# Relational graph attention with edge sorting, segment softmax, aggregation and normalization

A Trainium2 kernel in raw Bass, and a series of changes to it. Each change is traced through the code, then its result is given.

The kernel projects node features to query, key and value tables in DRAM and sorts all edges, plus P * NT dummy entries for the node columns, by destination. The main loop handles SB = 4 tiles of 128 sorted entries per iteration: gathers fill rings in SBUF, TensorE lifts the queries, VectorE forms scores, and all three compute engines share the softmax weights of each chunk of G = 32 tiles. LAG - 1 iterations later ScalarE scales the values and TensorE multiplies them by a one-hot matrix into PSUM banks 0 to 3, and one iteration after that VectorE adds each tile's window of node columns into `acc`. Segments that touch a chunk's first or last entry are kept apart as head and tail records and added after the loop, before the final normalization. Counting semaphores such as `s_pay`, `s_agg`, `s_acc` and `s_rec` order the engines.

## The inputs

The reference program's inputs, by name, type and shape:

~~~text
x: float32 [6250, 256]
src: int32 [100000]
dst: int32 [100000]
edge_type_5: int32 [100000]
L0_gnn_Wq: float32 [5, 256, 256]
L0_gnn_bq: float32 [5, 256]
L0_gnn_Wk: float32 [5, 256, 256]
L0_gnn_bk: float32 [5, 256]
L0_gnn_Wv: float32 [5, 256, 256]
L0_gnn_bv: float32 [5, 256]
L0_gnn_bias: float32 [256]
~~~

## The kernel

This version passes the check below. Parts that the changes do not touch are left out, as marked.

~~~python
from contextlib import ExitStack
import concourse.bass as bass
from concourse import mybir
P = 128
def gnn_kernel(nc, x, src, dst, etype, Wq, bq, Wk, bk, Wv, bv, bias, out):
    f32, i32, u16, bf16 = mybir.dt.float32, mybir.dt.int32, mybir.dt.uint16, mybir.dt.bfloat16
    ALU, ACT, AX = mybir.AluOpType, mybir.ActivationFunctionType, mybir.AxisListType
    DVE, SPE = mybir.EngineType.DVE, mybir.EngineType.SP
    N, C = x.shape
    R = Wq.shape[0]
    H = 4
    D = C // H
    E = src.shape[0]
    KC = C // P
    NT = -(-N // P)
    LASTN = N - (NT - 1) * P
    SCALE = float(D) ** -0.5
    EPS = 1e-5
    BIG = 1.0e38
    UNITS = 3 * R
    QC = -(-R // 2)
    NOQ = NT * QC
    NO = NOQ + NT * R
    CH = 2 * C
    SRCS = 8192
    F = 1024
    FH = F // P
    T = 800
    FULL = E // T
    assert FULL * T == E and T + NT <= F and 96 < FULL <= P
    DUM = NT
    PAD = 1.9999998807907104
    HI = 8192
    DUMMY = R * SRCS
    G = 32
    NCK = -(-(E + P * NT) // (P * G))
    TT = NCK * G
    USED = -(-(E + P * NT) // P)
    SB = 4
    NSB = TT // SB
    PERC = G // SB
    LAG = 12
    KL = 5
    KS = 19
    KSTEP = next(k for k in range(1, KS) if k * KL % KS == 1)
    QS = 3
    W = P + 2
    ACCW = P * NT
    N0MAX = P * (NT - 1)
    assert TT - SB < USED <= TT
    RB = 32
    ROWS = -(-USED // FH)
    BLK = -(-(N * R + ROWS + ROWS * (RB - 1)) // (RB * P))
    NQ = BLK * RB
    EASE = 72
    assert F % RB == 0 and FH * P == F
    kv_tab = nc.dram_tensor("kv_tab", (R * N, 2 * C), f32).ap()
    q_tab = nc.dram_tensor("q_tab", (N * R, C), f32).ap()
    q_seg = nc.dram_tensor("q_seg", (NQ * P, C), f32).ap()
    seg_tab = nc.dram_tensor("seg_tab", (P * F // RB, RB), i32).ap()
    rel_tab = nc.dram_tensor("rel_tab", (P, F), bf16).ap()
    base_tab = nc.dram_tensor("base_tab", (P, FH), i32).ap()
    kv_rows = kv_tab.rearrange("(r n) c -> n r c", n=N)
    q_rows = q_tab.rearrange("(n r) c -> n r c", r=R)
    q_seg_rows = q_seg.rearrange("(b q i) c -> b i q c", q=P, i=RB)
    rel_rows = rel_tab.rearrange("p f -> (p f)")
    NET = []
    TURNS = []
    cur = 1
    def add_layer(kind, dist):
        nonlocal cur
        NET.append((kind, dist, 0, cur))
        NET.append((kind, dist, 1, cur))
        cur = 1 - cur
    for k in range(1, 11):
        add_layer("flip", 1 << (k - 1))
# ... lines 77 to 94 left out
    OS = None
    for o in range(NO):
# ... lines 97 to 106 left out
        elif OS is None and pe_at >= sort_at + 100:
            OS = o
    OA = QC * (OS // QC + 1)
    OP = OS - 3
    assert OP not in turn_at and OP > max(turn_at)
    Z = NOQ - 3
    assert OS < OA < NOQ and Z + 15 + NCK + 4 < NO, Z
    ctx = ExitStack()
    with ctx:
        def sb(name, shape, dt=f32):
            return ctx.enter_context(nc.sbuf_tensor(name, shape, dt))
        def sem(name):
            return ctx.enter_context(nc.semaphore(name))
        ident = sb("ident", [P, P])
        iota_f = sb("iota_f", [P, W])
        eps_t = sb("eps_t", [P, 1])
        part_f = sb("part_f", [P, 1])
        kvidx = sb("kvidx", [P, TT], i32)
        base_row = sb("base_row", [1, TT], i32)
        n0i = sb("n0i", [1, TT], i32)
        reci = sb("reci", [1, 2 * NCK], i32)
        same = sb("same", [P, NCK - 1])
        nrel = sb("nrel", [P, TT])
        XF = sb("XF", [P, NCK, P + 1], bf16)
        PEN = sb("PEN", [P, P + 1], bf16)
        anyc = sb("anyc", [P, NCK, 4])
        recM = sb("recM", [P, 2, 32])
        recD = sb("recD", [P, 2, 32])
        recS = sb("recS", [P, 2, 32])
        recT = sb("recT", [P, 2, 2, 32])
        acc = sb("acc", [P, 2, ACCW])
        REGION = 34650
        region = sb("region", [P, REGION])
        top = 0
        def cut(words):
            nonlocal top
            top += words
            assert top <= REGION, top
            return region[:, top - words:top]
        w_sb = cut(KC * UNITS * C).rearrange("p (k u c) -> p k u c", k=KC, c=C)
        b_sb = cut(2 * R * C)
        b3 = cut(R * C // 2)[0:3].bitcast(bf16)
        XS = 4
        x_sb = cut(XS * C).rearrange("p (s c) -> p s c", s=XS)
        stage_q = cut(2 * R * C).rearrange("p (s w) -> p s w", s=2)
        PQ = 14
        pq = cut(PQ * C).rearrange("p (s c) -> p s c", s=PQ)
        stage = cut(2 * 2 * R * C).rearrange("p (s w) -> p s w", s=2)
        bq_sb = stage[:, 1, 0:R * C]
        keys = [cut(F), cut(F)]
        lof, real, segi_w, is_head, is_tail = cut(TT), cut(TT), cut(TT), cut(TT), cut(TT)
        segi = segi_w.bitcast(i32)
        src_i, dst_i, typ_i = lof.bitcast(i32)[:, 0:T], real.bitcast(i32)[:, 0:T], segi[:, 0:T]
        signs = cut(7 * P).rearrange("p (k n) -> p k n", k=7)
        bits_i = cut(8 * P).bitcast(i32).rearrange("p (k n) -> p k n", k=8)
        part_i = cut(2).bitcast(i32)
        odd = cut(1)
        dum_i = cut(DUM).bitcast(i32)
        segp = cut(TT + 1)
        sel0, selL, shiftm, wrapm = cut(P), cut(P), cut(P), cut(P)
        iota_i = cut(W).bitcast(i32)
# ... lines 168 to 174 left out
        other = keys[cur]
        nodef = other[:, 0:TT]
        XT = bits_i.rearrange("p k n -> p (k n)").bitcast(f32)[:, 0:TT + 1]
        n0f = signs.rearrange("p k n -> p (k n)")[0:1, 0:TT]
        pqf, st0, st1 = pq.rearrange("p s c -> p (s c)"), stage[:, 0, :], stage[:, 1, R * C:2 * R * C]
        rk, word, place = keys[cur], pqf[:, 0:F].bitcast(i32), pqf[:, F:2 * F].bitcast(i32)
# ... lines 181 to 189 left out
        RING = SB * KS * C
# ... lines 191 to 206 left out
        XQ = 8
# ... lines 208 to 228 left out
        sums = ctx.enter_context(nc.psum_tensor("sums", [P, 4, 512], f32))
        bank = [sums[:, i, :] for i in range(4)]
        pairs = ctx.enter_context(nc.psum_tensor("pairs", [P, 2, 512], f32))
        bank += [pairs[:, i, :] for i in range(2)]
        bank += [ctx.enter_context(nc.psum_tensor(f"bank{i}", [P, 512], f32)) for i in (6, 7)]
# ... lines 234 to 247 left out
        s_tabs, s_list, s_base = sem("s_tabs"), sem("s_list"), sem("s_base_row")
        s_pq = [sem(f"s_pq{i}") for i in range(PQ)]
        s_pqout = [sem(f"s_pqout{i}") for i in range(PQ)]
        s_kvout = [sem("s_kvout0"), sem("s_kvout1")]
        s_qout = [sem("s_qout0"), sem("s_qout1")]
        s_dve = sem("s_dve")
        s_sort, s_turn, s_back = sem("s_sort"), sem("s_turn"), sem("s_back")
        s_node, s_cast, s_castc, s_shift, s_XT, s_rep, s_XR, s_X = (sem("s_node"), sem("s_cast"), sem("s_castc"),
                                                              sem("s_shift"), sem("s_XT"), sem("s_rep"), sem("s_XR"), sem("s_X"))
        s_ready = sem("s_ready")
        s_got = [sem(f"s_got{i}") for i in range(KL)]
        s_gotq = [sem(f"s_gotq{i}") for i in range(QS)]
        s_rel = [sem(f"s_rel{i}") for i in range(QS)]
        s_oht, s_lift, s_mul, s_sc = sem("s_oht"), sem("s_lifted"), sem("s_mul"), sem("s_sc")
        s_ST, s_S, s_ends, s_rowT, s_row, s_cr, s_carT, s_car = (
            sem("s_ST"), sem("s_S"), sem("s_ends"), sem("s_rowT"), sem("s_row"), sem("s_cr"), sem("s_carT"), sem("s_car"))
        s_M, s_d, s_exp, s_D, s_al, s_aT, s_alT = (sem("s_M"), sem("s_d"), sem("s_exp"), sem("s_D"), sem("s_al"),
                                                    sem("s_aT"), sem("s_alT"))
        s_oh = sem("s_oh")
        s_pay, s_agg, s_acc, s_rec, s_recc = sem("s_pay"), sem("s_agg"), sem("s_acc"), sem("s_rec"), sem("s_recc")
        s_r1, s_r2, s_r3, s_r4, s_r5, s_r6, s_r7, s_r8, s_r9, s_r10 = (sem(f"s_rec_{n}") for n in (
            "turned", "picked", "spread", "diff", "exp", "scaled", "sum", "vturned", "v", "back"))
        s_racc = sem("s_rec_added")
        s_xf = [sem(f"s_xf{i}") for i in range(XQ)]
        s_xb, s_yp = sem("s_xb"), sem("s_yp")
        s_of = [sem(f"s_of{i}") for i in range(8)]
        s_y, s_var, s_std, s_norm, s_o = sem("s_y"), sem("s_var"), sem("s_std"), sem("s_norm"), sem("s_o")
        class Chain:
            def __init__(self, eng, sem):
                self.eng, self.sem, self.n = eng, sem, 0
            def go(self, ins):
                self.n += 1
                ins.then_inc(self.sem, 1)
            def join(self):
                self.eng.wait_ge(self.sem, self.n)
            def __call__(self, ins):
                self.go(ins)
                self.join()
        def chunk(o):
            if o < NOQ:
                c0 = (o % QC) * CH
                return o // QC, 2 * R * C + c0, min(CH, R * C - c0)
            return (o - NOQ) // R, (o - NOQ) % R * CH, CH
        def wait_evicted(eng, o):
            if o < OA:
                eng.wait_ge(s_evA, o + 1)
            else:
                eng.wait_ge(s_evD, o - OA + 1)
        def gathered(s):
            return 16 * SB * (s // KL + 1) - (16 * (TT - USED) if s == NSB - 1 else 0)
        def spot(s):
            return KSTEP * s % KS
        def piece(s):
            c, k = (s + 1) // PERC - 1, (s + 1) % PERC
            return (c, k) if 0 <= c < NCK else (0, PERC)
        def done_chunks(j):
            done = (j - EASE) * (NO - NOQ) // NQ
            return NOQ - OA + done if done > 0 else 0
        def wait_pq_out(eng):
            for i in range(PQ):
                eng.wait_ge(s_pqout[i], 16 * len(range(i, NQ, PQ)))
        def nodes(t):
            return P if t < NT - 1 else LASTN
        def group(g):
            assert NT % 4 == 1
            k = min(4, NT - 4 * g)
            return (P if 4 * g + k < NT else LASTN), 4 * (g % 2), k
        def parts(t):
            return ((0, P),) if t < NT - 1 else ((0, LASTN // 16 * 16), (LASTN // 16 * 16, LASTN))
        block = ctx.enter_context(nc.Block())
        @block.gpsimd
        def _(pool):
            c = Chain(pool, s_pool)
            def diagonal(t, base, step):
                c(nc.gpsimd.memset(t[:], 0.0))
                c(nc.gpsimd.affine_select(out=t[:], in_=t[:], compare_op=ALU.not_equal, fill=1.0,
                                          base=base, pattern=[[step, P]], channel_multiplier=1))
# ... lines 325 to 353 left out
            for b in range(BLK):
                pool.indirect_dma_start(seg_list[:, b * RB:(b + 1) * RB], None, seg_tab,
                                        bass.IndirectOffsetOnAxis(ap=blk_i[:, b:b + 1], axis=0)).then_inc(s_list, 16)
            pool.wait_ge(s_list, 16 * BLK)
            pool.wait_ge(s_qout[0], 16 * (NT // 2 + 2))
            pool.wait_ge(s_qout[1], 16 * (NT // 2))
            for j in range(NQ):
                if done_chunks(j) > 0:
                    pool.wait_ge(s_evD, done_chunks(j))
                if j >= PQ:
                    pool.wait_ge(s_pqout[j % PQ], 16 * (j // PQ))
                pool.indirect_dma_start(pq[:, j % PQ, :], None, q_tab,
                                        bass.IndirectOffsetOnAxis(ap=seg_list[:, j:j + 1], axis=0)
                                        ).then_inc(s_pq[j % PQ], 16)
            pool.wait_ge(s_ready, 1)
            for s in range(NSB):
                if s >= KS - KL:
                    pool.wait_ge(s_agg, SB * (s - KS + KL + 1))
                if s >= KL:
                    pool.wait_ge(s_mul, s - KL + 1)
# ... lines 374 to 388 left out
        def _(sp):
            def load_x(t):
                n = nodes(t)
                sp.dma_start(x_sb[0:n, t % XS, :], x[t * P:t * P + n, :]).then_inc(s_x[t % XS], 16)
# ... lines 393 to 409 left out
            def keep_queries(j):
                sp.wait_ge(s_pq[j % PQ], 16 * (j // PQ + 1))
                sp.dma_start(q_seg_rows[j // RB, j % RB], pq[:, j % PQ, :]).then_inc(s_pqout[j % PQ], 16)
            for t in range(NT):
                if t + XS < NT:
# ... lines 415 to 425 left out
            for s in range(NSB):
# ... lines 427 to 434 left out
                for i in range(SB):
                    sp.dma_start(qring[:, s % QS, i, :], q_seg[bass.ds(at[i], P), :]).then_inc(s_gotq[s % QS], 16)
            sp.wait_ge(s_lift, NSB)
            sp.dma_start(bias_sb[:], bias.rearrange("(o c) -> o c", o=1).broadcast_to([P, C])).then_inc(s_bias, 16)
            def load_xf(t):
                for lo, hi in parts(t):
                    sp.dma_start(xf[lo:hi, t % XQ, :], x[t * P + lo:t * P + hi, :]).then_inc(s_xf[t % XQ], 16)
# ... lines 442 to 455 left out
        def _(pe):
            pe.wait_ge(s_const, 1)
            def turn_x(t):
                n = nodes(t)
                pe.wait_ge(s_x[t % XS], 16 * (t // XS + 1))
                if t > 0:
                    pe.wait_ge(s_xTc, t)
                for k in range(KC):
                    done = nc.tensor.transpose(bank[4][:, k * P:k * P + n], x_sb[0:n, t % XS, k * P:(k + 1) * P],
                                               ident[0:n, 0:n])
                done.then_inc(s_xT, 1)
# ... lines 467 to 477 left out
            def prefix():
                pe.wait_ge(s_nblk, 1)
                nc.tensor.matmul(bank[7][:, 0:1], tri[:], nblk[:], start=True, stop=True)
                nc.tensor.matmul(bank[7][:, P:2 * P], nblk[:].broadcast_to([P, P]), tri[:], start=True, stop=True
                                 ).then_inc(s_prefix, 1)
# ... lines 483 to 491 left out
            def shift_rows():
                pe.wait_ge(s_castc, 1)
                for b, lo, hi in ((5, 0, 512), (6, 512, TT)):
                    nc.tensor.matmul(bank[b][:, 0:hi - lo], shiftm[:], segp[:, lo + 1:hi + 1], start=True, stop=False)
                    done = nc.tensor.matmul(bank[b][:, 0:hi - lo], wrapm[:], segp[:, lo:hi], start=False, stop=True)
                done.then_inc(s_shift, 1)
            def turn_same(k):
                pe.wait_ge(s_rep, k + 1)
                if k >= 2:
                    pe.wait_ge(s_X, k - 1)
                b = bank[5 + k % 2]
                nc.tensor.transpose(b[:, 0:P], by_head[:, k % 2, :], ident[:])
                nc.tensor.transpose(b[:, P:P + 1], by_head_next[:, k % 2, :], ident[0:1, 0:1]).then_inc(s_XR, 1)
# ... lines 505 to 538 left out
            def turn_rows(c, m):
                pe.wait_ge(s_ends, 2 * c + m + 1)
                for u, col in enumerate((ends[:, 0, P - 1:P], ends[:, 1, 0:1],
                                         anyc[:, c, 2 - 2 * m:3 - 2 * m], anyc[:, c, 3 - 2 * m:4 - 2 * m])):
                    done = nc.tensor.transpose(bank[7][0:1, u * P:(u + 1) * P], col, ident[:])
                done.then_inc(s_rowT, 1)
            def turn_carries(c, m):
                pe.wait_ge(s_cr, 2 * c + m + 1)
                nc.tensor.transpose(bank[7][:, 0:1], cfw[:, 0:P], ident[0:1, 0:1])
                nc.tensor.transpose(bank[7][:, 1:2], cbw[:, 1:P + 1], ident[0:1, 0:1]).then_inc(s_carT, 1)
            def weights_a(s):
                c, k = piece(s)
                if k == 1:
                    turn_rows(c, 0)
                if k == 3:
                    turn_carries(c, 1)
            def weights_b(s):
                c, k = piece(s)
                if k == 0:
                    pe.wait_ge(s_sc, s + 1)
                    nc.tensor.transpose(bank[6][:, 0:P], sc[:, c % 2, :, :].rearrange("p h g -> p (h g)"), ident[:]
                                        ).then_inc(s_ST, 1)
                if k == 1:
                    turn_carries(c, 0)
                if k == 2:
                    turn_rows(c, 1)
                if k == 3:
                    pe.wait_ge(s_al, c + 1)
                    nc.tensor.transpose(bank[6][:, P:2 * P], al[:], ident[:]).then_inc(s_aT, 1)
            def aggregate(q, tiles):
                if tiles[0] == 0:
                    pe.wait_ge(s_pay, q + 1)
                    pe.wait_ge(s_oh, q + 1)
                    if q > 0:
                        pe.wait_ge(s_acc, SB * q)
                        pe.wait_ge(s_rec, q)
                for i in tiles:
                    for h in range(2):
                        done = nc.tensor.matmul(bank[i][:, h * W:(h + 1) * W], ring_v[:, i, spot(q), h * P:(h + 1) * P],
                                                oneh[:, q % 2, i, :], start=True, stop=True)
                    done.then_inc(s_agg, 1)
            def lift(s):
                pe.wait_ge(s_gotq[s % QS], 16 * SB * (s // QS + 1))
                pe.wait_ge(s_oht, s + 1)
                if s > 0:
                    pe.wait_ge(s_mul, s)
                for i in range(SB):
                    done = nc.tensor.matmul(qk[:, i, :], oht[:, s % 2, i * P:(i + 1) * P], qring[:, s % QS, i, :],
                                            start=True, stop=True)
                done.then_inc(s_lift, 1)
            pe.wait_ge(s_ready, 1)
            for s in range(NSB + LAG):
                q = s - LAG + 1
                if s < NSB:
                    lift(s)
                weights_a(s)
                if 0 <= q < NSB:
                    aggregate(q, (0, 1))
                weights_b(s)
                if 0 <= q < NSB:
                    aggregate(q, (2, 3))
            pe.wait_ge(s_acc, TT)
            pe.wait_ge(s_recc, NCK)
            for u, t in enumerate((recM, recD, recS)):
                done = nc.tensor.transpose(bank[6][0:64, u * P:(u + 1) * P], t[:].rearrange("p s c -> p (s c)"), ident[:])
            done.then_inc(s_r1, 1)
            pe.wait_ge(s_r2, 1)
            for h in range(H):
                done = nc.tensor.transpose(bank[7][0:64, h * 64:(h + 1) * 64],
                                           M4[0:64, h:h + 1].broadcast_to([64, 64]), ident[0:64, 0:64])
            done.then_inc(s_r3, 1)
            pe.wait_ge(s_r6, 1)
            nc.tensor.matmul(bank[7][0:64, 256:256 + H], eq[0:64, :], dw4[0:64, :], start=True, stop=True
                             ).then_inc(s_r7, 1)
# ... lines 613 to 622 left out
            for t in range(NT):
# ... lines 624 to 627 left out
                for half in range(2):
                    done = nc.tensor.matmul(y[0:n, half * P:(half + 1) * P], acc[:, half, t * P:t * P + n], ident[:],
                                            start=True, stop=True)
                done.then_inc(s_yp, 1)
        @block.scalar
        def _(act):
# ... lines 634 to 639 left out
            def copy_xT(t):
                n = nodes(t)
                act.wait_ge(s_xT, t + 1)
                nc.scalar.copy(acc[:, :, t * P:t * P + n],
                               bank[4][:, 0:C].rearrange("p (k n) -> p k n", k=KC)[:, :, 0:n]).then_inc(s_xTc, 1)
            def evict(o):
# ... lines 646 to 652 left out
                to = stage_q[0:n, t % 2, c0 - 2 * R * C:c0 - 2 * R * C + w] if o < NOQ else stage[0:n, t % 2, c0:c0 + w]
                nc.scalar.copy(to, bank[o % 4][0:n, 0:w]).then_inc(s_evA, 1)
            def store_kv(t):
                last = NOQ + R * (t + 1) - 1
# ... lines 657 to 672 left out
            for o in range(NO):
# ... lines 674 to 677 left out
                if o in turn_at and TURNS[turn_at[o]][1] == "toR":
                    m = turn_at[o]
                    act.wait_ge(s_turn, 2 * m + 1)
                    nc.scalar.copy(keys[1 - TURNS[m][2]][:, 512:1024], bank[6][:]).then_inc(s_back, 1)
                if Z + 13 <= o < Z + 13 + NCK:
                    k = o - Z - 13
                    act.wait_ge(s_XR, k + 1)
                    nc.scalar.copy(XF[:, k, :], bank[5 + k % 2][:, 0:P + 1]).then_inc(s_X, 1)
                if Z + 12 <= o < Z + 12 + NCK:
                    repeat_heads(o - Z - 12)
# ... lines 688 to 694 left out
            def move_rows(n):
                act.wait_ge(s_rowT, n)
                nc.scalar.copy(rows[:], bank[7][0:1, :].rearrange("p (d n) -> p d n", d=4)).then_inc(s_row, 1)
            def move_carries(n):
                act.wait_ge(s_carT, n)
                nc.scalar.copy(car[:], bank[7][:, 0:2]).then_inc(s_car, 1)
            def weights_a(s):
                c, k = piece(s)
                if k == 1:
                    move_rows(2 * c + 1)
                if k == 2:
                    act.wait_ge(s_d, c + 1)
                    nc.scalar.activation(x_ex[:], d_sb[:], ACT.Exp, scale=SCALE).then_inc(s_exp, 1)
                    nc.scalar.copy(recM[:, :, c], M_sb[:, 0:P:P - 1])
                if k == 3:
                    move_carries(2 * c + 2)
            def weights_b(s):
                c, k = piece(s)
                if k == 0:
                    act.wait_ge(s_ST, c + 1)
                    nc.scalar.copy(S_sb[:], bank[6][:, 0:P]).then_inc(s_S, 1)
                if k == 1:
                    move_carries(2 * c + 1)
                if k == 2:
                    move_rows(2 * c + 2)
                if k == 3:
                    act.wait_ge(s_D, c + 1)
                    nc.scalar.copy(recD[:, :, c], D_sb[:, 0:P:P - 1])
                    act.wait_ge(s_aT, c + 1)
                    nc.scalar.copy(alT[:], bank[6][:, P:2 * P].rearrange("p (h g) -> p h g", h=H)).then_inc(s_alT, 1)
            def payload(q, tiles):
                if tiles[0] == 0:
                    act.wait_ge(s_alT, q // PERC + 1)
                    act.wait_ge(s_got[q % KL], gathered(q))
                for i in tiles:
                    g = SB * (q % PERC) + i
                    for h in range(H):
                        done = nc.scalar.activation(ring_v[:, i, spot(q), h * D:(h + 1) * D],
                                                    ring_v[:, i, spot(q), h * D:(h + 1) * D], ACT.Copy,
                                                    scale=alT[:, h, g:g + 1])
                if tiles[-1] == SB - 1:
                    done.then_inc(s_pay, 1)
            act.wait_ge(s_ready, 1)
            for s in range(NSB + LAG):
                q = s - LAG + 1
                if 0 <= q < NSB:
                    payload(q, (0, 1))
                weights_a(s)
                if 0 <= q < NSB:
                    payload(q, (2, 3))
                weights_b(s)
            act.wait_ge(s_r4, 1)
            nc.scalar.activation(w4[0:64, :], d4[0:64, :], ACT.Exp, scale=SCALE).then_inc(s_r5, 1)
            def normalize(t):
                n = nodes(t)
                act.wait_ge(s_norm, t // 4 + 1)
                if t >= 8:
                    act.wait_ge(s_of[t % 8], 16 * (t // 8))
                nc.scalar.activation(of[0:n, t % 8, :], ys[0:n, t % 8, :], ACT.Identity,
                                     bias=shift[0:n, t % 8:t % 8 + 1], scale=rstd[0:n, t % 8:t % 8 + 1]
                                     ).then_inc(s_o, 1)
            for g in range((NT + 3) // 4):
                n, lo, k = group(g)
# ... lines 758 to 763 left out
        def _(dve):
# ... lines 765 to 775 left out
            dve.wait_ge(s_const, 1)
            c.go(nc.vector.tensor_scalar(first[:, T:T + DUM, 1], dum_i[:], float(HI), None, ALU.add))
            c(nc.vector.tensor_scalar(part_i[:, 1:2], part_i[:, 0:1], 1, None, ALU.bitwise_and))
            c.go(nc.vector.tensor_scalar(odd[:], part_i[:, 1:2], -2.0, 1.0, ALU.mult, ALU.add))
# ... lines 780 to 782 left out
            dve.wait_ge(s_edges, 96)
            c.go(nc.vector.scalar_tensor_tensor(out=first[:, 0:T, 0], in0=typ_i[:], scalar=float(SRCS), in1=src_i[:],
                                                op0=ALU.mult, op1=ALU.add))
            c(nc.vector.tensor_scalar(first[:, 0:T, 1], dst_i[:], float(HI), None, ALU.add))
            c(nc.vector.tensor_scalar(keys[1][:], keys[0][:], odd[:, 0:1], None, ALU.mult))
            def sort_entry(e):
# ... lines 789 to 815 left out
            def indices(step):
# ... lines 817 to 834 left out
                if step == 4:
                    nc.vector.tensor_scalar(nodef[:], nodef[:], float(P * NT), None, ALU.min).then_inc(s_node, 1)
                    dve.wait_ge(s_node, 1)
                    c(nc.vector.tensor_scalar(n0i[:], nodef[0:1, :], float(N0MAX), None, ALU.min))
                rel = lof
                if step == 7:
                    dve.wait_ge(s_cast, 1)
                    c.go(nc.vector.scalar_tensor_tensor(out=rel[:, 0:512], in0=bank[5][:], scalar=float(N0MAX),
                                                        in1=nodef[:, 0:512], op0=ALU.min, op1=ALU.subtract))
                    c.go(nc.vector.scalar_tensor_tensor(out=rel[:, 512:TT], in0=bank[6][:, 0:TT - 512],
                                                        scalar=float(N0MAX), in1=nodef[:, 512:TT], op0=ALU.min,
                                                        op1=ALU.subtract))
                    both = bank[7][:, 0:4 * NCK].rearrange("p (u c) -> p u c", u=4)
                    c.go(nc.vector.tensor_scalar(reci.rearrange("p (s c) -> p s c", s=2), both[0:1, 2:4, :],
                                                 float(ACCW - 2), None, ALU.min))
                    c(nc.vector.tensor_copy(same[:], both[:, 3, 0:NCK - 1]))
                    c.go(nc.vector.tensor_tensor(same[:], same[:], both[:, 2, 1:NCK], ALU.is_equal))
                    nc.vector.tensor_copy(recS[:, :, 0:NCK], both[:, 0:2, :]).then_inc(s_castc, 1)
                    dve.wait_ge(s_castc, 1)
                    c.join()
                seg3 = segp[:, 1:TT + 1].rearrange("p (c g) -> p c g", g=G)
                if step == 8:
                    head = recS[:, 0, 0:NCK].unsqueeze(2).broadcast_to([P, NCK, G])
                    c(nc.vector.tensor_tensor(is_head.rearrange("p (c g) -> p c g", g=G), seg3, head, ALU.is_equal))
                    c(nc.vector.tensor_tensor(is_head[:], is_head[:], real[:], ALU.mult))
                if step == 9:
                    tail = recS[:, 1, 0:NCK].unsqueeze(2).broadcast_to([P, NCK, G])
                    c(nc.vector.tensor_tensor(is_tail.rearrange("p (c g) -> p c g", g=G), seg3, tail, ALU.is_equal))
                    c(nc.vector.tensor_tensor(is_tail[:], is_tail[:], real[:], ALU.mult))
                if step == 10:
                    c(nc.vector.tensor_tensor(is_tail[:], is_tail[:], is_head[:], ALU.is_gt))
                    c(nc.vector.tensor_tensor(nrel[:, 0:NCK], recS[:, 0, 0:NCK], recS[:, 1, 0:NCK], ALU.not_equal))
                    c(nc.vector.scalar_tensor_tensor(out=recS[:, 1, 0:NCK], in0=recS[:, 1, 0:NCK], scalar=1.0,
                                                     in1=nrel[:, 0:NCK], op0=ALU.add, op1=ALU.mult))
                    c(nc.vector.tensor_scalar(recS[:, 1, 0:NCK], recS[:, 1, 0:NCK], -1.0, None, ALU.add))
                if step == 11:
                    dve.wait_ge(s_shift, 1)
                    c.go(nc.vector.tensor_tensor(XT[:, 0:512], segp[:, 1:513], bank[5][:], ALU.is_equal))
                    c(nc.vector.tensor_tensor(XT[:, 512:TT], segp[:, 513:TT + 1], bank[6][:, 0:TT - 512], ALU.is_equal))
                    nc.vector.memset(XT[0:1, 0:TT + 1:G], 0.0).then_inc(s_XT, 1)
                if step == 12:
                    c(nc.vector.tensor_tensor(real[:], real[:], is_head[:], ALU.subtract))
                    c(nc.vector.tensor_tensor(real[:], real[:], is_tail[:], ALU.subtract))
                if step == 13:
                    c(nc.vector.scalar_tensor_tensor(out=nrel[:], in0=rel[:], scalar=1.0, in1=real[:],
                                                     op0=ALU.subtract, op1=ALU.mult))
                    c(nc.vector.tensor_scalar(nrel[:], nrel[:], -1.0, -1.0, ALU.mult, ALU.add))
                if step == 14:
                    c(nc.vector.scalar_tensor_tensor(out=nrel[:], in0=is_head[:], scalar=float(P + 1), in1=nrel[:],
                                                     op0=ALU.mult, op1=ALU.add))
                    c(nc.vector.scalar_tensor_tensor(out=nrel[:], in0=is_tail[:], scalar=float(P + 2), in1=nrel[:],
                                                     op0=ALU.mult, op1=ALU.add))
                if step == 15 + NCK:
                    dve.wait_ge(s_X, NCK)
                    c.go(nc.vector.tensor_reduce(anyc[:, :, 0], XF[:, :, 0:P], AX.X, ALU.min))
                if step == 16 + NCK:
                    c(nc.vector.tensor_reduce(anyc[:, :, 1], XF[:, :, 1:P + 1], AX.X, ALU.min))
                    c(nc.vector.tensor_scalar(anyc[:, :, 2:4], anyc[:, :, 0:2], 1.0, BIG, ALU.subtract, ALU.mult))
            def ranks():
                lo = rk.bitcast(u16).rearrange("p (f z) -> p f z", z=2)[:, :, 0]
                c.go(nc.vector.tensor_scalar(seg_r[:], rk.bitcast(i32), 13, 0xFFFF,
                                             ALU.logical_shift_right, ALU.bitwise_and))
                c.go(nc.vector.tensor_scalar(cum[:], lo, float(DUMMY), None, ALU.is_lt))
                c.go(nc.vector.tensor_scalar(tri[:], iota_f[:, 0:P], part_f[:, 0:1], None, ALU.is_gt))
                c(nc.vector.memset(first_r[:, 0:1], 1.0))
# ... lines 900 to 903 left out
                c.go(nc.vector.tensor_scalar(base_l[:], cum[:, 0:F:P], 1.0, 0.0, ALU.subtract, ALU.max))
                c(nc.vector.tensor_scalar(cmp32[:], iota_f[:, 0:RB], float(RB), cum[:, F - 1:F], ALU.mult, ALU.is_lt))
                nc.vector.tensor_reduce(nblk[:], cmp32[:], AX.X, ALU.add).then_inc(s_nblk, 1)
                nc.vector.scalar_tensor_tensor(out=rel_b.rearrange("p (f n) -> p f n", n=P),
# ... lines 908 to 921 left out
                c(nc.vector.tensor_scalar(moved[:], word[:], 13, None, ALU.logical_shift_right))
                c(nc.vector.scalar_tensor_tensor(out=place[:], in0=moved[:], scalar=float(R - 8), in1=place[:],
                                                 op0=ALU.mult, op1=ALU.add))
                dve.wait_ge(s_prefix, 1)
                before, row = bank[7][:, 0:1], bank[7][:, P:2 * P].unsqueeze(1).broadcast_to([P, BLK, P])
                c.go(nc.vector.tensor_scalar(b32[:], before, float(RB), None, ALU.mult))
                c(nc.vector.tensor_scalar(bval[:], iota_f[:, 0:BLK], float(P), part_f[:, 0:1], ALU.mult, ALU.add))
                c.go(nc.vector.tensor_scalar(base_i[:], base_l[:], b32[:, 0:1], None, ALU.add))
# ... lines 930 to 974 left out
            def turned_one_hot(s):
                dve.wait_ge(s_rel[s % QS], 16 * (s // QS + 1))
                if s >= 2:
                    dve.wait_ge(s_lift, s - 1)
                nc.vector.tensor_scalar(oht[:, s % 2, :], bcr[:, s % QS, :], part_f[:, 0:1], None, ALU.is_equal
                                        ).then_inc(s_oht, 1)
            def scores(s):
                dve.wait_ge(s_got[s % KL], gathered(s))
                dve.wait_ge(s_lift, s + 1)
                if s > 0:
                    dve.wait_ge(s_sc, s)
                nc.vector.tensor_tensor(prod, ring_k[:, :, spot(s), :], qk, ALU.mult).then_inc(s_mul, 1)
                dve.wait_ge(s_mul, s + 1)
                g = SB * (s % PERC)
                nc.vector.tensor_reduce(sc[:, (s // PERC) % 2, :, g:g + SB].rearrange("p h g -> p g h"),
                                        prod.rearrange("p i (h d) -> p i h d", h=H), AX.X, ALU.add).then_inc(s_sc, 1)
            def scans(to, data, flags, op, start):
                c.go(nc.vector.tensor_tensor_scan(to[:, 0, :], flags[:, 0:P], data[:], start[0], op[0], op[1]))
                return nc.vector.tensor_tensor_scan(to[:, 1, ::-1], flags[:, P:0:-1], data[:, ::-1], start[1],
                                                    op[0], op[1])
            def carries(k, m, op):
                dve.wait_ge(s_row, 2 * k + m + 1)
                c.go(nc.vector.tensor_tensor_scan(cfw[:, 1:P + 1], rows[:, 2, :], rows[:, 0, :], 0.0, op[0], op[1]))
                nc.vector.tensor_tensor_scan(cbw[:, P - 1::-1], rows[:, 3, ::-1], rows[:, 1, ::-1], 0.0, op[0], op[1]
                                             ).then_inc(s_cr, 1)
            peak, total = (ALU.add, ALU.max), (ALU.mult, ALU.add)
            def weights_a(s):
                k, age = piece(s)
                if age == 1:
                    c(nc.vector.tensor_scalar(PEN[:], XF[:, k, :], 1.0, BIG, ALU.subtract, ALU.mult))
                    dve.wait_ge(s_S, k + 1)
                    scans(ends, S_sb, PEN, peak, (-BIG, -BIG)).then_inc(s_ends, 1)
                if age == 2:
                    dve.wait_ge(s_car, 2 * k + 1)
                    c(scans(full, S_sb, PEN, peak, (car[:, 0:1], car[:, 1:2])))
                    c(nc.vector.tensor_tensor(M_sb[:], full[:, 0, :], full[:, 1, :], ALU.max))
                    nc.vector.tensor_tensor(d_sb[:], S_sb[:], M_sb[:], ALU.subtract).then_inc(s_d, 1)
                if age == 3:
                    carries(k, 1, total)
            def weights_b(s):
                k, age = piece(s)
                if age == 1:
                    carries(k, 0, peak)
                if age == 2:
                    dve.wait_ge(s_exp, k + 1)
                    scans(ends, x_ex, XF[:, k, :], total, (0.0, 0.0)).then_inc(s_ends, 1)
                if age == 3:
                    dve.wait_ge(s_car, 2 * k + 2)
                    c(scans(full, x_ex, XF[:, k, :], total, (car[:, 0:1], car[:, 1:2])))
                    c(nc.vector.tensor_tensor(D_sb[:], full[:, 0, :], full[:, 1, :], ALU.add))
                    nc.vector.tensor_tensor(D_sb[:], D_sb[:], x_ex[:], ALU.subtract).then_inc(s_D, 1)
                    dve.wait_ge(s_D, k + 1)
                    c(nc.vector.reciprocal(al[:], D_sb[:]))
                    nc.vector.tensor_tensor(al[:], al[:], x_ex[:], ALU.mult).then_inc(s_al, 1)
            def one_hot(q):
                for i in range(SB):
                    t = q * SB + i
                    done = nc.vector.tensor_scalar(oneh[:, q % 2, i, :], iota_f[:], nrel[:, t:t + 1], None, ALU.is_equal)
                done.then_inc(s_oh, 1)
            def accumulate(q):
                _, at = nc.values_load_multi_w_load_instructions(
                    n0i[0:1, q * SB:(q + 1) * SB], engines=[DVE], min_val=0, max_val=N0MAX,
                    skip_runtime_bounds_check_because="the program limits them")
                for i in range(SB):
                    t = q * SB + i
                    dve.wait_ge(s_agg, t + 1)
                    if t > 0:
                        dve.wait_ge(s_acc, t)
                    nc.vector.tensor_tensor(acc[:, :, bass.ds(at[i], P)], acc[:, :, bass.ds(at[i], P)],
                                            bank[i][:, 0:2 * W].rearrange("p (h n) -> p h n", h=2)[:, :, 0:P], ALU.add
                                            ).then_inc(s_acc, 1)
                nc.vector.tensor_reduce(recP[:, q % PERC, :].rearrange("p (h r) -> p h r", h=2),
                                        sums[:, :, 0:2 * W].rearrange("p i (h n) -> p h n i", h=2)[:, :, P:W, :],
                                        AX.X, ALU.add).then_inc(s_rec, 1)
                if q % PERC == PERC - 1:
                    dve.wait_ge(s_rec, q + 1)
                    nc.vector.tensor_reduce(recT[:, :, :, q // PERC],
                                            recP.rearrange("p s (h r) -> p h r s", h=2), AX.X, ALU.add
                                            ).then_inc(s_recc, 1)
            PART = 784
            for s in range(NSB + LAG):
                q = s - LAG + 1
                if s < ACCW // PART:
                    c(nc.vector.memset(acc[:, :, s * PART:(s + 1) * PART], 0.0))
                if s == 0:
                    turned_one_hot(0)
                if s + 1 < NSB:
                    turned_one_hot(s + 1)
                if 0 <= q < NSB:
                    one_hot(q)
                weights_a(s)
                if q > 0:
                    accumulate(q - 1)
                weights_b(s)
                if s < NSB:
                    scores(s)
            dve.wait_ge(s_agg, TT)
            dve.wait_ge(s_r1, 1)
            turned = bank[6]
            for to, u in ((M4, 0), (D4, 1)):
                pick = turned[0:64, u * P:(u + 1) * P].rearrange("r (h g) -> r h g", h=H)
                c.go(nc.vector.tensor_copy(to[0:32, :], pick[0:32, :, 0]))
                c.go(nc.vector.tensor_copy(to[32:64, :], pick[32:64, :, G - 1]))
            c.join()
            nc.vector.tensor_copy(segc[0:64, :], turned[0:64, 2 * P:2 * P + 1]).then_inc(s_r2, 1)
            dve.wait_ge(s_r2, 1)
            c(nc.vector.tensor_scalar(eq[0:64, :], recS[0:64].rearrange("p s c -> p (s c)"), segc[0:64, 0:1], None,
                                      ALU.is_equal))
            c(nc.vector.tensor_scalar(pn[0:64, :], eq[0:64, :], 1.0, BIG, ALU.subtract, ALU.mult))
# ... lines 1084 to 1104 left out
            c(nc.vector.tensor_tensor(pairV[:, :, 0, 0:NCK - 1], tails, pairV[:, :, 0, 0:NCK - 1], ALU.add))
            def add_record(j, at, width, values):
                if j > 0:
                    dve.wait_ge(s_racc, j)
                nc.vector.tensor_tensor(acc[:, :, bass.ds(at, width)], acc[:, :, bass.ds(at, width)], values, ALU.add
                                        ).then_inc(s_racc, 1)
            for lo in range(NCK, 2 * NCK, 4):
                n = min(4, 2 * NCK - lo)
                _, at = nc.values_load_multi_w_load_instructions(
                    reci[0:1, lo:lo + n], engines=[DVE], min_val=0, max_val=ACCW - 2,
                    skip_runtime_bounds_check_because="the program limits them")
# ... lines 1116 to 1136 left out
            def scale(g):
                n, lo, k = group(g)
                dve.wait_ge(s_var, 4 * g + k)
                dve.wait_ge(s_std, g + 1)
                c(nc.vector.reciprocal(rstd[0:n, lo:lo + k], std[0:n, lo:lo + k]))
                nc.vector.scalar_tensor_tensor(out=shift[0:n, lo:lo + k], in0=mv[0:n, lo:lo + k, 0], scalar=-1.0,
                                               in1=rstd[0:n, lo:lo + k], op0=ALU.mult, op1=ALU.mult).then_inc(s_norm, 1)
# ... lines 1144 to 1148 left out
_INS = ["x", "src", "dst", "edge_type_5", "L0_gnn_Wq", "L0_gnn_bq", "L0_gnn_Wk", "L0_gnn_bk", "L0_gnn_Wv",
        "L0_gnn_bv", "L0_gnn_bias"]
def kernel(**inputs):
# ... lines 1152 to 1156 left out
    args = [nc.dram_tensor(n, a.shape, mybir.dt.from_np(a.dtype), kind="ExternalInput").ap()
            for n, a in arrays.items()]
    out = nc.dram_tensor("out_0", inputs["x"].shape, mybir.dt.float32, kind="ExternalOutput").ap()
# ... lines 1160 to 1162 left out
~~~

## The check

Each version is built for the chip and then run in the instruction-level simulator with its race detector on. The run must end, and the outputs must be finite and agree with the reference within bounds. A version can fail by a data race (a PSUM bank conflict among them), a semaphore race, a deadlock, NaN or inf, wrong values, a read of memory that it has not written, or a refusal by the build. The simulator fills memory that was never written with NaN and refuses most reads of bytes that still belong to an earlier tile.

## Change 1, to the kernel above

~~~diff
--- before.py
+++ after.py
@@ -5,7 +5,7 @@
 def gnn_kernel(nc, x, src, dst, etype, Wq, bq, Wk, bk, Wv, bv, bias, out):
     f32, i32, u16, bf16 = mybir.dt.float32, mybir.dt.int32, mybir.dt.uint16, mybir.dt.bfloat16
     ALU, ACT, AX = mybir.AluOpType, mybir.ActivationFunctionType, mybir.AxisListType
-    DVE, SPE = mybir.EngineType.DVE, mybir.EngineType.SP
+    DVE, SPE, ACTE = mybir.EngineType.DVE, mybir.EngineType.SP, mybir.EngineType.Activation
     N, C = x.shape
     R = Wq.shape[0]
     H = 4
@@ -46,7 +46,7 @@
     QS = 3
     W = P + 2
     ACCW = P * NT
-    N0MAX = P * (NT - 1)
+    N0MAX = P * NT
     assert TT - SB < USED <= TT
     RB = 32
     ROWS = -(-USED // FH)
@@ -134,8 +134,8 @@
         recD = sb("recD", [P, 2, 32])
         recS = sb("recS", [P, 2, 32])
         recT = sb("recT", [P, 2, 2, 32])
-        acc = sb("acc", [P, 2, ACCW])
-        REGION = 34650
+        acc = sb("acc", [P, 2, N0MAX + P + 1])
+        REGION = 34394
         region = sb("region", [P, REGION])
         top = 0
         def cut(words):
@@ -149,7 +149,7 @@
         XS = 4
         x_sb = cut(XS * C).rearrange("p (s c) -> p s c", s=XS)
         stage_q = cut(2 * R * C).rearrange("p (s w) -> p s w", s=2)
-        PQ = 14
+        PQ = 13
         pq = cut(PQ * C).rearrange("p (s c) -> p s c", s=PQ)
         stage = cut(2 * 2 * R * C).rearrange("p (s w) -> p s w", s=2)
         bq_sb = stage[:, 1, 0:R * C]
@@ -264,6 +264,7 @@
         s_M, s_d, s_exp, s_D, s_al, s_aT, s_alT = (sem("s_M"), sem("s_d"), sem("s_exp"), sem("s_D"), sem("s_al"),
                                                     sem("s_aT"), sem("s_alT"))
         s_oh = sem("s_oh")
+        s_placed = sem("s_placed")
         s_pay, s_agg, s_acc, s_rec, s_recc = sem("s_pay"), sem("s_agg"), sem("s_acc"), sem("s_rec"), sem("s_recc")
         s_r1, s_r2, s_r3, s_r4, s_r5, s_r6, s_r7, s_r8, s_r9, s_r10 = (sem(f"s_rec_{n}") for n in (
             "turned", "picked", "spread", "diff", "exp", "scaled", "sum", "vturned", "v", "back"))
@@ -570,6 +571,7 @@
                     pe.wait_ge(s_pay, q + 1)
                     pe.wait_ge(s_oh, q + 1)
                     if q > 0:
+                        pe.wait_ge(s_placed, SB * q)
                         pe.wait_ge(s_acc, SB * q)
                         pe.wait_ge(s_rec, q)
                 for i in tiles:
@@ -597,6 +599,7 @@
                 weights_b(s)
                 if 0 <= q < NSB:
                     aggregate(q, (2, 3))
+            pe.wait_ge(s_placed, TT)
             pe.wait_ge(s_acc, TT)
             pe.wait_ge(s_recc, NCK)
             for u, t in enumerate((recM, recD, recS)):
@@ -734,6 +737,18 @@
                                                     scale=alT[:, h, g:g + 1])
                 if tiles[-1] == SB - 1:
                     done.then_inc(s_pay, 1)
+            def place_windows(q):
+                _, at = nc.values_load_multi_w_load_instructions(
+                    n0i[0:1, q * SB:(q + 1) * SB], engines=[ACTE], min_val=0, max_val=N0MAX,
+                    skip_runtime_bounds_check_because="the program limits them")
+                for i in range(SB):
+                    t = q * SB + i
+                    act.wait_ge(s_agg, t + 1)
+                    if t > 0:
+                        act.wait_ge(s_placed, t)
+                    nc.scalar.copy(acc[:, :, bass.ds(at[i] + 1, P)],
+                                   bank[i][:, 0:2 * W].rearrange("p (h n) -> p h n", h=2)[:, :, 1:P + 1]
+                                   ).then_inc(s_placed, 1)
             act.wait_ge(s_ready, 1)
             for s in range(NSB + LAG):
                 q = s - LAG + 1
@@ -742,6 +757,8 @@
                 weights_a(s)
                 if 0 <= q < NSB:
                     payload(q, (2, 3))
+                if q > 0:
+                    place_windows(q - 1)
                 weights_b(s)
             act.wait_ge(s_r4, 1)
             nc.scalar.activation(w4[0:64, :], d4[0:64, :], ACT.Exp, scale=SCALE).then_inc(s_r5, 1)
@@ -1039,9 +1056,10 @@
                     t = q * SB + i
                     dve.wait_ge(s_agg, t + 1)
                     if t > 0:
+                        dve.wait_ge(s_placed, t)
                         dve.wait_ge(s_acc, t)
-                    nc.vector.tensor_tensor(acc[:, :, bass.ds(at[i], P)], acc[:, :, bass.ds(at[i], P)],
-                                            bank[i][:, 0:2 * W].rearrange("p (h n) -> p h n", h=2)[:, :, 0:P], ALU.add
+                    nc.vector.tensor_tensor(acc[:, :, bass.ds(at[i], 1)], acc[:, :, bass.ds(at[i], 1)],
+                                            bank[i][:, 0:2 * W].rearrange("p (h n) -> p h n", h=2)[:, :, 0:1], ALU.add
                                             ).then_inc(s_acc, 1)
                 nc.vector.tensor_reduce(recP[:, q % PERC, :].rearrange("p (h r) -> p h r", h=2),
                                         sums[:, :, 0:2 * W].rearrange("p i (h n) -> p h n i", h=2)[:, :, P:W, :],
@@ -1051,11 +1069,10 @@
                     nc.vector.tensor_reduce(recT[:, :, :, q // PERC],
                                             recP.rearrange("p s (h r) -> p h r s", h=2), AX.X, ALU.add
                                             ).then_inc(s_recc, 1)
-            PART = 784
             for s in range(NSB + LAG):
                 q = s - LAG + 1
-                if s < ACCW // PART:
-                    c(nc.vector.memset(acc[:, :, s * PART:(s + 1) * PART], 0.0))
+                if s == 0:
+                    c(nc.vector.memset(acc[:, :, 0:1], 0.0))
                 if s == 0:
                     turned_one_hot(0)
                 if s + 1 < NSB:
@@ -1063,11 +1080,11 @@
                 if 0 <= q < NSB:
                     one_hot(q)
                 weights_a(s)
-                if q > 0:
-                    accumulate(q - 1)
                 weights_b(s)
                 if s < NSB:
                     scores(s)
+                if q > 0:
+                    accumulate(q - 1)
             dve.wait_ge(s_agg, TT)
             dve.wait_ge(s_r1, 1)
             turned = bank[6]
~~~

The change has ScalarE copy columns 1 to P of each tile's window into `acc` in `place_windows`, while `accumulate`, moved after `scores`, adds only column 0. Two things are to be checked: whether the waits on `s_placed` and `s_acc` order every conflicting access of `acc` and `bank[i]` by the two engines, and whether every `acc` column is written by a window before it is added to or read.

`place_windows` waits for `s_agg` at `t + 1` and, for `t > 0`, for `s_placed` at `t`; then ScalarE reads columns 1 to P of `bank[i]`. `accumulate` waits for `s_agg` at `t + 1`, and under `if t > 0:` for `s_placed` and `s_acc` at `t`; then VectorE reads column 0 of the same `bank[i]`. For the first tile both engines wait on `s_agg` alone, so one TensorE increment releases both onto bank 0, all 128 partitions. For later tiles `s_placed` at `t` covers only copies of earlier tiles. Nothing orders the two reads of one tile. The Trainium skill's page on PSUM forbids two engines in one bank and quadrant at the same time, reads against reads and disjoint columns included. The `recP` reduction has the same gap on bank 3, but the first add comes earlier.

In `acc`, `memset` writes column 0. The dummies give every node column an entry, so window starts rise by at most P, and the column that an add touches was written by that `memset` or by earlier copies, which `s_placed` at `t` covers. The collision on the PSUM bank remains.

Verdict: it fails with a data race.

Result: the version failed with a data race.

~~~text
PsumBankConflict: PSUM bank conflict (core 0): DVE READ(sums) and the earlier Activation READ(sums) both use PSUM bank 0, partitions 0-31, and nothing orders them: the earlier instruction is Activation instruction #388 and engine DVE is only synchronized with Activation instructions through #371. Two engines may not access one 2048-byte PSUM bank within the same 32-partition quadrant at the same time, reads included and whether or not their bytes overlap (here partitions 0-127 on Activation and 0-127 on DVE): the bank is one single-ported RAM per partition and the hardware does not arbitrate. On trn2 the NEFF runs to completion and NRT reports TRAINIUM_NC_ERROR_TYPE_PSUM_COLLISION (NRT_EXEC_COMPLETED_WITH_ERR, code 1004), a colliding read can return corrupted data and a colliding Activation or DVE write is mostly dropped; measured for every pairing of a PE write, an Activation read or write and a DVE read or write in one block, clean across quadrants and across banks. Order the two with a semaphore wait, or put them on different banks. (neuron-cc's scheduler fences such pairs, in a pass concourse does not run; Tile serializes the accesses to each PSUM bank.)
[cut]
~~~

## Change 2, to the kernel above

~~~diff
--- before.py
+++ after.py
@@ -5,7 +5,7 @@
 def gnn_kernel(nc, x, src, dst, etype, Wq, bq, Wk, bk, Wv, bv, bias, out):
     f32, i32, u16, bf16 = mybir.dt.float32, mybir.dt.int32, mybir.dt.uint16, mybir.dt.bfloat16
     ALU, ACT, AX = mybir.AluOpType, mybir.ActivationFunctionType, mybir.AxisListType
-    DVE, SPE = mybir.EngineType.DVE, mybir.EngineType.SP
+    DVE, SPE, ACTE = mybir.EngineType.DVE, mybir.EngineType.SP, mybir.EngineType.Activation
     N, C = x.shape
     R = Wq.shape[0]
     H = 4
@@ -46,7 +46,7 @@
     QS = 3
     W = P + 2
     ACCW = P * NT
-    N0MAX = P * (NT - 1)
+    N0MAX = P * NT
     assert TT - SB < USED <= TT
     RB = 32
     ROWS = -(-USED // FH)
@@ -134,8 +134,8 @@
         recD = sb("recD", [P, 2, 32])
         recS = sb("recS", [P, 2, 32])
         recT = sb("recT", [P, 2, 2, 32])
-        acc = sb("acc", [P, 2, ACCW])
-        REGION = 34650
+        acc = sb("acc", [P, 2, N0MAX + P + 1])
+        REGION = 34394
         region = sb("region", [P, REGION])
         top = 0
         def cut(words):
@@ -149,7 +149,7 @@
         XS = 4
         x_sb = cut(XS * C).rearrange("p (s c) -> p s c", s=XS)
         stage_q = cut(2 * R * C).rearrange("p (s w) -> p s w", s=2)
-        PQ = 14
+        PQ = 13
         pq = cut(PQ * C).rearrange("p (s c) -> p s c", s=PQ)
         stage = cut(2 * 2 * R * C).rearrange("p (s w) -> p s w", s=2)
         bq_sb = stage[:, 1, 0:R * C]
@@ -264,6 +264,7 @@
         s_M, s_d, s_exp, s_D, s_al, s_aT, s_alT = (sem("s_M"), sem("s_d"), sem("s_exp"), sem("s_D"), sem("s_al"),
                                                     sem("s_aT"), sem("s_alT"))
         s_oh = sem("s_oh")
+        s_placed = sem("s_placed")
         s_pay, s_agg, s_acc, s_rec, s_recc = sem("s_pay"), sem("s_agg"), sem("s_acc"), sem("s_rec"), sem("s_recc")
         s_r1, s_r2, s_r3, s_r4, s_r5, s_r6, s_r7, s_r8, s_r9, s_r10 = (sem(f"s_rec_{n}") for n in (
             "turned", "picked", "spread", "diff", "exp", "scaled", "sum", "vturned", "v", "back"))
@@ -570,6 +571,7 @@
                     pe.wait_ge(s_pay, q + 1)
                     pe.wait_ge(s_oh, q + 1)
                     if q > 0:
+                        pe.wait_ge(s_placed, SB * q)
                         pe.wait_ge(s_acc, SB * q)
                         pe.wait_ge(s_rec, q)
                 for i in tiles:
@@ -597,6 +599,7 @@
                 weights_b(s)
                 if 0 <= q < NSB:
                     aggregate(q, (2, 3))
+            pe.wait_ge(s_placed, TT)
             pe.wait_ge(s_acc, TT)
             pe.wait_ge(s_recc, NCK)
             for u, t in enumerate((recM, recD, recS)):
@@ -734,6 +737,18 @@
                                                     scale=alT[:, h, g:g + 1])
                 if tiles[-1] == SB - 1:
                     done.then_inc(s_pay, 1)
+            def place_windows(q):
+                _, at = nc.values_load_multi_w_load_instructions(
+                    n0i[0:1, q * SB:(q + 1) * SB], engines=[ACTE], min_val=0, max_val=N0MAX,
+                    skip_runtime_bounds_check_because="the program limits them")
+                for i in range(SB):
+                    t = q * SB + i
+                    act.wait_ge(s_agg, t + 1)
+                    if t > 0:
+                        act.wait_ge(s_placed, t)
+                    nc.scalar.copy(acc[:, :, bass.ds(at[i] + 1, P)],
+                                   bank[i][:, 0:2 * W].rearrange("p (h n) -> p h n", h=2)[:, :, 1:P + 1]
+                                   ).then_inc(s_placed, 1)
             act.wait_ge(s_ready, 1)
             for s in range(NSB + LAG):
                 q = s - LAG + 1
@@ -742,6 +757,8 @@
                 weights_a(s)
                 if 0 <= q < NSB:
                     payload(q, (2, 3))
+                if q > 0:
+                    place_windows(q - 1)
                 weights_b(s)
             act.wait_ge(s_r4, 1)
             nc.scalar.activation(w4[0:64, :], d4[0:64, :], ACT.Exp, scale=SCALE).then_inc(s_r5, 1)
@@ -1038,10 +1055,11 @@
                 for i in range(SB):
                     t = q * SB + i
                     dve.wait_ge(s_agg, t + 1)
+                    dve.wait_ge(s_placed, t + 1)
                     if t > 0:
                         dve.wait_ge(s_acc, t)
-                    nc.vector.tensor_tensor(acc[:, :, bass.ds(at[i], P)], acc[:, :, bass.ds(at[i], P)],
-                                            bank[i][:, 0:2 * W].rearrange("p (h n) -> p h n", h=2)[:, :, 0:P], ALU.add
+                    nc.vector.tensor_tensor(acc[:, :, bass.ds(at[i], 1)], acc[:, :, bass.ds(at[i], 1)],
+                                            bank[i][:, 0:2 * W].rearrange("p (h n) -> p h n", h=2)[:, :, 0:1], ALU.add
                                             ).then_inc(s_acc, 1)
                 nc.vector.tensor_reduce(recP[:, q % PERC, :].rearrange("p (h r) -> p h r", h=2),
                                         sums[:, :, 0:2 * W].rearrange("p i (h n) -> p h n i", h=2)[:, :, P:W, :],
@@ -1051,11 +1069,10 @@
                     nc.vector.tensor_reduce(recT[:, :, :, q // PERC],
                                             recP.rearrange("p s (h r) -> p h r s", h=2), AX.X, ALU.add
                                             ).then_inc(s_recc, 1)
-            PART = 784
             for s in range(NSB + LAG):
                 q = s - LAG + 1
-                if s < ACCW // PART:
-                    c(nc.vector.memset(acc[:, :, s * PART:(s + 1) * PART], 0.0))
+                if s == 0:
+                    c(nc.vector.memset(acc[:, :, 0:1], 0.0))
                 if s == 0:
                     turned_one_hot(0)
                 if s + 1 < NSB:
@@ -1063,11 +1080,11 @@
                 if 0 <= q < NSB:
                     one_hot(q)
                 weights_a(s)
-                if q > 0:
-                    accumulate(q - 1)
                 weights_b(s)
                 if s < NSB:
                     scores(s)
+                if q > 0:
+                    accumulate(q - 1)
             dve.wait_ge(s_agg, TT)
             dve.wait_ge(s_r1, 1)
             turned = bank[6]
~~~

The change lets ScalarE copy window columns 1 to P into `acc` in `place_windows`, after which `accumulate`, moved behind `scores`, waits for `s_placed` at `t + 1` and adds column 0. Two things are to be checked: whether the waits among `aggregate`, `place_windows` and `accumulate` form no cycle, and whether the overwriting windows leave every `acc` column with its full sum and no stale or record value.

In iteration `s`, `aggregate(q, (0, 1))` waits for `s_placed` and `s_acc` at `SB * q`. ScalarE reaches `place_windows(q - 1)` after `weights_a(s)`, which needs only both other engines' `weights_a(s)`, ahead of that aggregate; its `s_agg` belongs to the previous iteration. VectorE's `weights_b(s)` needs ScalarE's `weights_a(s)`, and `scores(s)` needs `lift(s)`, first on TensorE. So `accumulate` runs, and no wait leads back. Its `s_placed` at `t + 1` also separates the two reads of `bank[i]`.

With `N0MAX = P * NT` a window starts at its tile's first node, and since every node column has an entry, starts rise by 0 to P. A node above the start has no earlier entry, so overwriting loses nothing; a continued node is column 0 and is added. The last write is column `N0MAX + P`, inside `acc`. Head sums in column P land at start + P. The next window rewrites that column unless its start is P higher; such a tile holds P nodes with one entry each, the first node's being its dummy, which sorts last, so its head sum is 0.

Verdict: it passes the check.

Result: the version passed the check.

## Change 3, to the kernel above

~~~diff
--- before.py
+++ after.py
@@ -880,9 +880,9 @@
                                                      op0=ALU.subtract, op1=ALU.mult))
                     c(nc.vector.tensor_scalar(nrel[:], nrel[:], -1.0, -1.0, ALU.mult, ALU.add))
                 if step == 14:
-                    c(nc.vector.scalar_tensor_tensor(out=nrel[:], in0=is_head[:], scalar=float(P + 1), in1=nrel[:],
+                    c(nc.vector.scalar_tensor_tensor(out=nrel[:], in0=is_head[:], scalar=float(P + 2), in1=nrel[:],
                                                      op0=ALU.mult, op1=ALU.add))
-                    c(nc.vector.scalar_tensor_tensor(out=nrel[:], in0=is_tail[:], scalar=float(P + 2), in1=nrel[:],
+                    c(nc.vector.scalar_tensor_tensor(out=nrel[:], in0=is_tail[:], scalar=float(P + 3), in1=nrel[:],
                                                      op0=ALU.mult, op1=ALU.add))
                 if step == 15 + NCK:
                     dve.wait_ge(s_X, NCK)
~~~

The change raises the constants that step 14 adds to `nrel` for head and tail edges by one each, to `P + 2` and `P + 3`. Two things are to be checked: whether both resulting `nrel` values match a column of `iota_f` within `W`, and whether the columns `P:W` that `accumulate` reduces into `recP` hold the head sums first and the tail sums second.

Step 12 takes head and tail edges out of `real`, and step 13 leaves every entry with `real` 0 at `nrel` -1. Step 14 then gives a head edge -1 + P + 2 = P + 1 and a tail edge -1 + P + 3 = P + 2. `iota_f` is `[P, W]` with `W = P + 2`, so its columns run from 0 to P + 1. `one_hot` compares with `ALU.is_equal`: a head edge selects column P + 1, and a tail edge selects none, so its row of `oneh` is all zero.

`aggregate` multiplies by that `oneh`, and `accumulate` reduces `[:, :, P:W, :]`, columns P and P + 1, into `recP` as `(h r)`. Slot 0 belongs to heads and slot 1 to tails, the order of `recM` and `recD`, which take `0:P:P - 1`. No entry selects column P, so every head slot is 0. Every tail slot holds head sums, and the tail sums are lost. Nodes whose segments touch a chunk's edges get finite but false sums, and the output is wrong there.

Verdict: it gives wrong values.

Result: the version gave wrong values.

~~~text
output 0 (6250, 256): relative error 3.368e-02 (under 2e-2 is asked for); farthest at (4341, 183): -2.4371395111083984 for 0.46739253401756287
~~~

## Change 4, to the kernel above

~~~diff
--- before.py
+++ after.py
@@ -55,13 +55,13 @@
     EASE = 72
     assert F % RB == 0 and FH * P == F
     kv_tab = nc.dram_tensor("kv_tab", (R * N, 2 * C), f32).ap()
-    q_tab = nc.dram_tensor("q_tab", (N * R, C), f32).ap()
+    q_tab = nc.dram_tensor("q_tab", (N * 8, C), f32).ap()
     q_seg = nc.dram_tensor("q_seg", (NQ * P, C), f32).ap()
     seg_tab = nc.dram_tensor("seg_tab", (P * F // RB, RB), i32).ap()
     rel_tab = nc.dram_tensor("rel_tab", (P, F), bf16).ap()
     base_tab = nc.dram_tensor("base_tab", (P, FH), i32).ap()
     kv_rows = kv_tab.rearrange("(r n) c -> n r c", n=N)
-    q_rows = q_tab.rearrange("(n r) c -> n r c", r=R)
+    q_rows = q_tab.rearrange("(n r) c -> n r c", r=8)[:, 0:R, :]
     q_seg_rows = q_seg.rearrange("(b q i) c -> b i q c", q=P, i=RB)
     rel_rows = rel_tab.rearrange("p f -> (p f)")
     NET = []
~~~

The change gives `q_tab` eight rows per node instead of `R`, with `q_rows` addressing the first `R` of each eight. Two things are to be checked: whether the row indices that `place` yields and `seg_list` carries into the gather use the same row pitch as `q_tab`, and whether every row of `q_tab` that the gather reads has been written through `q_rows`.

A key holds `dst + HI` in its high half and `typ * SRCS + src` in its low half, with `SRCS = 8192`. Shifting right by 13 and masking with 0xFFFF, as `seg_r` does, gives eight numbers per node. The line with `scalar=float(R - 8)` adds `moved` times R - 8 to `place`, which turns that pitch of 8 into a pitch of `R`. The gather hands `seg_list` to `bass.IndirectOffsetOnAxis` as row numbers of `q_tab`. So relation r of node n is fetched from row n * R + r, while the changed view stores it at row 8n + r.

`q_rows` now reaches rows 8n to 8n + R - 1 only. `R` is at most 7, because `DUMMY = R * SRCS` must fit the 16-bit low half, so rows 8n + R to 8n + 7 are never written. Node 1, relation 0 has index `R`: that is slot `R` of node 0's eight, unwritten and full of NaN. The gather moves such rows into `pq`. Written rows reached beyond node 0 hold another pair's query, a second fault, but the NaN is met first, at the gather itself.

Verdict: it produces NaN or inf.

Result: the version produced NaN or inf.

~~~text
NonfiniteError: q_tab has 12288 nan elements, 37.5% of the runs that the gather moves
~~~

## Change 5, on top of change 2

~~~diff
--- before.py
+++ after.py
@@ -44,7 +44,7 @@
     KS = 19
     KSTEP = next(k for k in range(1, KS) if k * KL % KS == 1)
     QS = 3
-    W = P + 2
+    W = P + 3
     ACCW = P * NT
     N0MAX = P * NT
     assert TT - SB < USED <= TT
@@ -599,7 +599,6 @@
                 weights_b(s)
                 if 0 <= q < NSB:
                     aggregate(q, (2, 3))
-            pe.wait_ge(s_placed, TT)
             pe.wait_ge(s_acc, TT)
             pe.wait_ge(s_recc, NCK)
             for u, t in enumerate((recM, recD, recS)):
@@ -897,9 +896,9 @@
                                                      op0=ALU.subtract, op1=ALU.mult))
                     c(nc.vector.tensor_scalar(nrel[:], nrel[:], -1.0, -1.0, ALU.mult, ALU.add))
                 if step == 14:
-                    c(nc.vector.scalar_tensor_tensor(out=nrel[:], in0=is_head[:], scalar=float(P + 1), in1=nrel[:],
+                    c(nc.vector.scalar_tensor_tensor(out=nrel[:], in0=is_head[:], scalar=float(P + 2), in1=nrel[:],
                                                      op0=ALU.mult, op1=ALU.add))
-                    c(nc.vector.scalar_tensor_tensor(out=nrel[:], in0=is_tail[:], scalar=float(P + 2), in1=nrel[:],
+                    c(nc.vector.scalar_tensor_tensor(out=nrel[:], in0=is_tail[:], scalar=float(P + 3), in1=nrel[:],
                                                      op0=ALU.mult, op1=ALU.add))
                 if step == 15 + NCK:
                     dve.wait_ge(s_X, NCK)
@@ -1062,7 +1061,7 @@
                                             bank[i][:, 0:2 * W].rearrange("p (h n) -> p h n", h=2)[:, :, 0:1], ALU.add
                                             ).then_inc(s_acc, 1)
                 nc.vector.tensor_reduce(recP[:, q % PERC, :].rearrange("p (h r) -> p h r", h=2),
-                                        sums[:, :, 0:2 * W].rearrange("p i (h n) -> p h n i", h=2)[:, :, P:W, :],
+                                        sums[:, :, 0:2 * W].rearrange("p i (h n) -> p h n i", h=2)[:, :, P + 1:W, :],
                                         AX.X, ALU.add).then_inc(s_rec, 1)
                 if q % PERC == PERC - 1:
                     dve.wait_ge(s_rec, q + 1)
~~~

The change widens `W` to `P + 3`, moves the head and tail records to columns `P + 1` and `P + 2`, and removes TensorE's final wait on `s_placed`. Two things are to be checked: whether `s_acc` reaching `TT` implies that every `place_windows` copy has completed, and whether `nrel`, `oneh`, the `recP` reduction and the buffers sized by `W` agree on the new layout and fit.

In `accumulate` each tile passes `dve.wait_ge(s_placed, t + 1)` before the add that increments `s_acc`. The add for `t = TT - 1`, the one that brings `s_acc` to `TT`, therefore follows `s_placed` at `TT`. `place_windows` runs for batches 0 to NSB - 1 with SB copies each, exactly `TT` increments, and the Trainium skill's PSUM page says an increment attached to an engine instruction fires on its completion. TensorE's remaining `pe.wait_ge(s_acc, TT)` thus implies that every copy is finished.

Step 14 now gives heads -1 + P + 2 = P + 1 and tails P + 2. `iota_f` is `W = P + 3` wide, columns 0 to P + 2, so `one_hot` matches both. The matmuls write `h * W:(h + 1) * W`, in all 262 of a bank's 512 fp32 words, and all readers split `0:2 * W` the same way. `P + 1:W` is two columns, head then tail, the order of `recP`. A tile's nodes span at most P columns, so column P is selected by no entry and `place_windows` copies zero from it. `iota_i` grows by one word under the assert in `cut`; where `oneh` is placed is not printed.

Verdict: it passes the check.

Result: the version passed the check.

## Change 6, on top of change 2

~~~diff
--- before.py
+++ after.py
@@ -44,7 +44,7 @@
     KS = 19
     KSTEP = next(k for k in range(1, KS) if k * KL % KS == 1)
     QS = 3
-    W = P + 2
+    W = P + 3
     ACCW = P * NT
     N0MAX = P * NT
     assert TT - SB < USED <= TT
@@ -1062,7 +1062,7 @@
                                             bank[i][:, 0:2 * W].rearrange("p (h n) -> p h n", h=2)[:, :, 0:1], ALU.add
                                             ).then_inc(s_acc, 1)
                 nc.vector.tensor_reduce(recP[:, q % PERC, :].rearrange("p (h r) -> p h r", h=2),
-                                        sums[:, :, 0:2 * W].rearrange("p i (h n) -> p h n i", h=2)[:, :, P:W, :],
+                                        sums[:, :, 0:2 * W].rearrange("p i (h n) -> p h n i", h=2)[:, :, P + 1:W, :],
                                         AX.X, ALU.add).then_inc(s_rec, 1)
                 if q % PERC == PERC - 1:
                     dve.wait_ge(s_rec, q + 1)
~~~

The change widens `W` to `P + 3` and has `accumulate` reduce columns `P + 1` to `W` into `recP`. Two things are to be checked: whether the head and tail values that step 14 gives `nrel` select exactly the columns that `accumulate` reduces, and whether column `P`, which `place_windows` copies into `acc`, holds only what the node sums may contain.

After step 13 head and tail edges stand at `nrel` -1. Step 14 is untouched and adds `P + 1` to heads and `P + 2` to tails, so a head edge has `nrel` P and a tail edge P + 1. With `W = P + 3`, `iota_f` has columns 0 to P + 2, and `one_hot` puts head sums in column P and tail sums in column P + 1; column P + 2 is selected by no entry. `accumulate` reduces `P + 1:W`, columns P + 1 and P + 2, into the two slots of `recP`. Slot 0, the heads', receives tail sums. Slot 1, the tails', receives 0. The head sums reach no record.

Column P holds those head sums, and `place_windows` copies `1:P + 1` of each half, so they land in `acc` at start + P. The next tile's window starts at most P higher and rewrites that column, unless the tile held P nodes with one entry each; this path neither restores the sums nor decides the outcome. `recM` and `recD` still pair slot 0 with heads, so segments at chunk edges are combined from the wrong sums and the output is wrong.

Verdict: it gives wrong values.

Result: the version gave wrong values.

~~~text
output 0 (6250, 256): relative error 3.266e-02 (under 2e-2 is asked for); farthest at (246, 140): 1.5206705331802368 for -0.8041092157363892
~~~

## Change 7, to the kernel above

~~~diff
--- before.py
+++ after.py
@@ -1051,11 +1051,10 @@
                     nc.vector.tensor_reduce(recT[:, :, :, q // PERC],
                                             recP.rearrange("p s (h r) -> p h r s", h=2), AX.X, ALU.add
                                             ).then_inc(s_recc, 1)
-            PART = 784
             for s in range(NSB + LAG):
                 q = s - LAG + 1
-                if s < ACCW // PART:
-                    c(nc.vector.memset(acc[:, :, s * PART:(s + 1) * PART], 0.0))
+                if s == 0:
+                    c(nc.vector.memset(acc[:, :, 0:1], 0.0))
                 if s == 0:
                     turned_one_hot(0)
                 if s + 1 < NSB:
~~~

The change replaces the piecewise memsets that zero `acc` during the first iterations with one memset of column 0 at `s == 0`. Two things are to be checked: whether every other column of `acc` holds zero when `accumulate` first adds a window to it, and whether what `copy_xT` stored in `acc` earlier cannot reach the sums that the output reads.

`accumulate` still runs `tensor_tensor` on `acc[:, :, bass.ds(at[i], P)]` as input and output, so each add reads P columns of both halves. The only zeroing left is `acc[:, :, 0:1]`. Every other column holds what came before: `copy_xT` writes `acc[:, :, t * P:t * P + n]` with `n = nodes(t)`, which is P for all blocks but the last and `LASTN` there. `parts` cuts the last block at `LASTN // 16 * 16`, so `LASTN` is below P. Columns N to ACCW - 1 are written by no printed instruction before the adds.

Window starts rise to the limit `N0MAX = P * (NT - 1)`, since the padded end of the list is clamped to it. A window there covers columns N0MAX to ACCW - 1 and includes the unwritten ones, so VectorE's add reads memory that was never written.

The leftover transposed x in columns 1 to N - 1 is a second fault: it is added into the sum of every node but the first. It raises nothing while the loop runs, so the unwritten read is met first. On the chip the y matmul stops at column N - 1, and the leftover x is what would spoil the output.

Verdict: it reads memory that it has not written, or goes out of bounds.

Result: the version read memory that it had not written, or went out of bounds.

~~~text
RuntimeError: Attempt to read data for sbuf tensor acc (id: 23) accessed memory that's partially uninitialized
~~~
